# A change to a kernel

A Trainium2 kernel in Tile for eight cores. Each change is traced through the code before it is run; then its result is given, and at the end why.

## The inputs

From the reference program:

~~~python
kernel_name = 'mk_sandwich_d2_jaxref_r8_d471f6'
~~~

The reference program's inputs, by name, type and shape, before any split over the cores:

~~~text
L0_attn_x: bfloat16 [2, 1024, 128]
L0_attn_Wq: bfloat16 [128, 128]
L0_attn_Wk: bfloat16 [128, 128]
L0_attn_Wv: bfloat16 [128, 128]
L0_attn_Wproj: bfloat16 [128, 128]
L0_attn_bproj: bfloat16 [128]
L0_attn_Wpre: bfloat16 [128, 128]
L0_attn_bpre: bfloat16 [128]
L0_attn_pi: bfloat16 [1]
L0_ffn_router_weight: bfloat16 [8, 128]
L0_ffn_ff_pre_act_weight: bfloat16 [8, 512, 128]
L0_ffn_gate_weight: bfloat16 [8, 512, 128]
L0_ffn_ff_post_act_weight: bfloat16 [8, 128, 512]
L1_attn_Wq: bfloat16 [128, 128]
L1_attn_Wk: bfloat16 [32, 128]
L1_attn_Wv: bfloat16 [32, 128]
L1_attn_Wo: bfloat16 [128, 128]
L1_attn_E: bfloat16 [255, 8]
L1_ffn_fc1_A: bfloat16 [32, 128, 64]
L1_ffn_fc1_B: bfloat16 [32, 64, 512]
L1_ffn_fc2_A: bfloat16 [32, 512, 64]
L1_ffn_fc2_B: bfloat16 [32, 64, 128]
L1_ffn_fc1_logits: bfloat16 [32]
L1_ffn_fc2_logits: bfloat16 [32]
~~~

## The kernel

This version passes the check below.

~~~python
import numpy as np
import ml_dtypes
from concourse import mybir
import concourse.bass as bass
AF = mybir.ActivationFunctionType
OP = mybir.AluOpType
AX = mybir.AxisListType
f32 = mybir.dt.float32
bf = mybir.dt.bfloat16
ALL = ("core_a", "core_b", "hbm")
GROUPS = [list(range(8))]
RS8 = float(1.0 / np.sqrt(8.0))
def input_shard_spec():
    return {
        "L0_attn_x": ("core_a", ("core_b", "hbm"), None),
        "L0_ffn_ff_pre_act_weight": (ALL, None, None),
        "L0_ffn_gate_weight": (ALL, None, None),
        "L0_ffn_ff_post_act_weight": (ALL, None, None),
        "L1_ffn_fc1_B": (None, None, ALL),
        "L1_ffn_fc2_A": (None, ALL, None),
    }
def _consts():
    p = np.arange(128)
    cb = np.zeros((128, 144), np.float32)
    cb[:, :128] = np.eye(128)
    cb[:, 128:144] = (p[:, None] // 8) == np.arange(16)[None]
    ce = np.zeros((128, 1024), np.float32)
    v = np.arange(512)
    j = 254 - np.clip(v - 128, 0, 254)
    for half in range(2):
        ce[:, 512 * half:512 * (half + 1)] = (p[:, None] + 128 * half) == j[None]
    pc = np.zeros((8, 128, 8), np.float32)
    for r in range(8):
        qb = r % 4
        pc[r, :, 0] = qb == 0
        pc[r, :, 1] = qb != 0
        pc[r, :, 2] = qb == 3
        pc[r, :, 3] = qb != 3
        for rr in range(1, 4):
            pc[r, :, 4 + rr] = qb + rr >= 4
    return cb.astype(ml_dtypes.bfloat16), ce.astype(ml_dtypes.bfloat16), pc
def kernel(tc, ins, outs):
    nc = tc.nc
    out = outs[0]
    cbn, cen, pcn = _consts()
    cb_d = nc.inline_tensor(cbn, name="cst_bf")
    ce_d = nc.inline_tensor(cen, name="cst_e")
    pc_d = nc.inline_tensor(pcn, name="cst_core")
    idf_d = nc.inline_tensor(np.eye(128, dtype=np.float32), name="cst_idf")
    pid = nc.partition_id()
    qb = pid % 4
    bat = pid // 4
    slots = [None] + [bat * 4 + (qb + rr) % 4 for rr in range(1, 4)]
    with tc.sbuf_pool(name="sb", bufs=1) as sb, tc.psum_pool(name="ps", bufs=1) as ps, \
            tc.tile_pool(name="dr", bufs=1, space=bass.MemoryType.DRAM) as dr:
        def mm(dt=f32):
            n = 512 if dt == f32 else 1024
            return ps.tile([128, n], dt, name="mm", tag="mm", bufs=1)
        def big(dt=f32):
            n = 1024 if dt == f32 else 2048
            return ps.tile([128, n], dt, name="S", tag="S", bufs=3)
        def ob():
            return ps.tile([128, 512], f32, name="O", tag="O", bufs=1)
        def tmp(shape, dt, name, bufs=2):
            return sb.tile(shape, dt, name=name, tag=name, bufs=bufs)
        def gather(dst, src):
            with tc.collective(replica_groups=GROUPS, shared_outs=[dst], sems=1) as cc:
                (recv,) = cc.sems
                inc = cc.remote_dma_broadcast_einops(dst, src, remote_sem=recv, repeat="R p f -> S p R f")
                cc.wait_inc(recv, inc, acquire=[dst])
        X = sb.tile([128, 2, 128], bf, name="X")
        x = ins["L0_attn_x"]
        nc.sync.dma_start(out=X[:], in_=x[0].rearrange("(n p) c -> p n c", p=128))
        cb = sb.tile([128, 144], bf, name="cb")
        nc.scalar.dma_start(out=cb[:], in_=cb_d[:, :])
        ident = cb[:, 0:128]
        msk = cb[:, 128:144]
        W0 = {}
        for k, e in (("Wq", nc.sync), ("Wk", nc.scalar), ("Wpre", nc.sync), ("Wv", nc.scalar)):
            W0[k] = sb.tile([128, 128], bf, name="W0" + k)
            e.dma_start(out=W0[k][:], in_=ins["L0_attn_" + k][:, :])
        bpre_r = sb.tile([1, 128], bf, name="bpre_r")
        nc.sync.dma_start(out=bpre_r[:], in_=ins["L0_attn_bpre"][:].unsqueeze(0))
        pib = sb.tile([128, 1], bf, name="pib")
        nc.sync.dma_start(out=pib[:], in_=ins["L0_attn_pi"][:].partition_broadcast(128))
        EW = sb.tile([128, 3, 4, 128], bf, name="EW")
        for i, k in enumerate(("ff_pre_act_weight", "gate_weight")):
            nc.sync.dma_start(out=EW[:, i], in_=ins["L0_ffn_" + k][0].rearrange("(n p) c -> p n c", p=128))
        nc.sync.dma_start(out=EW[:, 2], in_=ins["L0_ffn_ff_post_act_weight"][0].rearrange("h (n c) -> h n c", n=4))
        W0["Wproj"] = sb.tile([128, 128], bf, name="W0Wproj")
        nc.sync.dma_start(out=W0["Wproj"][:], in_=ins["L0_attn_Wproj"][:, :])
        rw_s = sb.tile([8, 128], bf, name="rw_s")
        nc.sync.dma_start(out=rw_s[:], in_=ins["L0_ffn_router_weight"][:, :])
        pc = sb.tile([128, 8], f32, name="pc")
        nc.sync.dma_start(out=pc[:], in_=pc_d[bass.ds(pid, 1)].rearrange("a p c -> p (a c)"))
        brow = sb.tile([128, 128], bf, name="brow")
        idf = sb.tile([128, 128], f32, name="idf")
        L1w = {k: sb.tile([rows, 128], bf, name="L1" + k) for k, rows in (("Wq", 128), ("Wk", 32), ("Wv", 32), ("Wo", 128))}
        Es = sb.tile([128, 2, 8], bf, name="Es")
        ce = sb.tile([128, 1024], bf, name="ce")
        A1 = sb.tile([128, 32, 64], bf, name="A1")
        B1 = sb.tile([128, 16, 64], bf, name="B1")
        A2 = sb.tile([64, 32, 64], bf, name="A2")
        B2 = sb.tile([128, 16, 128], bf, name="B2")
        lg = sb.tile([128, 2, 32], bf, name="lg")
        def touch(dsts, src):
            for d in dsts:
                nc.gpsimd.tensor_copy(d, src)
        def loads_b(src):
            touch([brow[0:1, 0:1], idf[0:1, 0:1], ce[0:1, 0:1]] + [L1w[k][0:1, 0:1] for k in L1w], src)
            nc.sync.dma_start(out=brow[:], in_=ins["L0_attn_bproj"][:].partition_broadcast(128))
            nc.sync.dma_start(out=idf[:], in_=idf_d[:, :])
            for k in L1w:
                nc.sync.dma_start(out=L1w[k][:], in_=ins["L1_attn_" + k][:, :])
            nc.gpsimd.memset(Es[:], 0.0)
            nc.sync.dma_start(out=Es[:, 0], in_=ins["L1_attn_E"][0:128, :])
            nc.sync.dma_start(out=Es[0:127, 1], in_=ins["L1_attn_E"][128:255, :])
            nc.sync.dma_start(out=ce[:], in_=ce_d[:, :])
        def loads_c(src):
            touch([A1[0:1, 0, 0:1], B1[0:1, 0, 0:1], A2[0:1, 0, 0:1], B2[0:1, 0, 0:1], lg[0:1, 0, 0:1], lg[0:1, 1, 0:1]], src)
            for i in (1, 2):
                nc.sync.dma_start(out=lg[:, i - 1], in_=ins["L1_ffn_fc%d_logits" % i][:].partition_broadcast(128))
            nc.sync.dma_start(out=A1[:], in_=ins["L1_ffn_fc1_A"].rearrange("p i r -> i p r"))
            nc.sync.dma_start(out=B1[:], in_=ins["L1_ffn_fc1_B"].rearrange("(n a) r f -> (a r) n f", a=2))
            nc.sync.dma_start(out=A2[:], in_=ins["L1_ffn_fc2_A"].rearrange("p f r -> f p r"))
            nc.sync.dma_start(out=B2[:], in_=ins["L1_ffn_fc2_B"].rearrange("(n a) r f -> (a r) n f", a=2))
        nhalf = sb.tile([128, 2], f32, name="nhalf")
        nc.gpsimd.memset(nhalf[:], -0.5)
        warm = sb.tile([128, 512], bf, name="warm")
        nc.vector.memset(warm[:], 0.0)
        ones = sb.tile([1, 512], bf, name="ones")
        nc.gpsimd.memset(ones[:], 1.0)
        def rstd(var, n):
            ve = tmp([128, n], f32, "ve%d" % n, 3)
            nc.vector.tensor_scalar(ve[:], var, 1e-5, None, OP.add)
            rs = tmp([128, n], f32, "rs%d" % n, 3)
            nc.gpsimd.tensor_tensor(rs[:], ve[:], nhalf[:, 0:n], OP.pow)
            return rs
        def ln_stats(src):
            st = tmp([128, 6], f32, "st", 3)
            nc.vector.bn_stats(st[:], src)
            mv = tmp([128, 2], f32, "mv", 3)
            nc.vector.bn_aggr(mv[:], st[:])
            return mv[:, 0:1], rstd(mv[:, 1:2], 1)[:]
        def layernorm(dst, src):
            m, r = ln_stats(src)
            nc.vector.tensor_scalar(dst, src, m, r, OP.subtract, OP.mult)
        def ln_res_ln(y, res, x_new, x_ln):
            m, r = ln_stats(y)
            z = tmp([128, 128], f32, "z_res", 3)
            nc.vector.scalar_tensor_tensor(z[:], y, r, res, OP.mult, OP.add)
            layernorm(x_ln, z[:])
            mr = tmp([128, 1], f32, "mr", 3)
            nc.gpsimd.tensor_tensor(mr[:], m, r, OP.mult)
            nc.gpsimd.tensor_scalar(x_new, z[:], mr[:], None, OP.subtract)
        def adv(g, n=1):
            for _ in range(n):
                next(g, None)
        def drain(*gens):
            gens = list(gens)
            while gens:
                for g in list(gens):
                    try:
                        next(g)
                    except StopIteration:
                        gens.remove(g)
        def gseq(*gens):
            for g in gens:
                yield from g
        ET = mybir.EngineType
        ms = tc.manual_schedule(engines={ET.PE, ET.DVE, ET.Pool})
        ms.__enter__()
        def heat(dst, n):
            for _ in range(n):
                nc.tensor.matmul(dst, warm[:, 0:128], warm[:, 0:dst.shape[-1]], start=True, stop=True)
        wp = ob()
        heat(wp[:], 12)
        st = sb.tile([128, 2, 6], f32, name="st2")
        mv = sb.tile([128, 2, 2], f32, name="mv2")
        for t in range(2):
            nc.vector.bn_stats(st[:, t], X[:, t])
        for t in range(2):
            nc.vector.bn_aggr(mv[:, t], st[:, t])
        rs2 = rstd(mv[:, :, 1], 2)
        mskf = sb.tile([128, 16], f32, name="mskf")
        nc.vector.tensor_copy(mskf[:], msk)
        xn = sb.tile([128, 2, 128], bf, name="xn")
        for t in range(2):
            nc.vector.tensor_scalar(xn[:, t], X[:, t], mv[:, t, 0:1], rs2[:, t:t + 1], OP.subtract, OP.mult)
        xnT = sb.tile([128, 4, 256], bf, name="xnT")
        p = mm(bf)
        for t in range(2):
            nc.tensor.transpose(p[:, t * 128:(t + 1) * 128], xn[:, t], ident)
        heat(wp[:], 2)
        nc.vector.tensor_copy(xnT[:, 0], p[:, 0:256])
        xnA = sb.tile([128, 8, 256], bf, name="xnA")
        gather(xnA[:], xnT[:, 0])
        Va = sb.tile([128, 8, 16, 9], bf, name="Va0")
        nc.gpsimd.memset(Va[:, 0:2], 1.0)
        nc.gpsimd.memset(Va[:, 2:8], 1.0)
        pis = sb.tile([128, 1], f32, name="pis")
        kT = sb.tile([128, 4, 256], bf, name="kT0")
        preT = sb.tile([128, 4, 256], bf, name="preT")
        EL = sb.tile([128, 8, 256], bf, name="EL")
        qz = sb.tile([128, 16, 256], bf, name="qz0")
        qT = sb.tile([128, 256], bf, name="qT0")
        preqs = sb.tile([128, 256], bf, name="preqs")
        xno = sb.tile([128, 2, 128], f32, name="xno")
        resid = sb.tile([128, 2, 128], f32, name="resid")
        def qzb(quad, qt):
            for h in range(4 * quad, 4 * quad + 4):
                nc.vector.tensor_scalar(qz[:, h, qt * 128:(qt + 1) * 128], qT[:, qt * 128:(qt + 1) * 128], mskf[:, h:h + 1], None, OP.mult)
        def pre_mm(p, r):
            nc.tensor.matmul(p, bpre_r[:], ones[:, 0:256], start=True, stop=False)
            nc.tensor.matmul(p, W0["Wpre"][:], xnT[:, r], start=False, stop=True)
        def pre_act(p):
            th = tmp([128, 256], f32, "th", 2)
            nc.scalar.activation(th[:], p, AF.Tanh, scale=0.5)
            return th
        def pre_dve(p, th, r):
            nc.vector.scalar_tensor_tensor(preT[:, r], th[:], 1.0, p, OP.add, OP.mult)
        def v_mm(p, r):
            for t in range(2):
                nc.tensor.matmul(p[:, t * 128:(t + 1) * 128], xnT[:, r, t * 128:t * 128 + 128], W0["Wv"][:], start=True, stop=True)
        def v_dve(p, r):
            nc.vector.tensor_copy(Va[:, 2 * r:2 * r + 2, :, 0:8].rearrange("p n h d -> p (n h) d"), p[:, 0:256].rearrange("p (n d) -> p n d", d=8))
        def el_mm(p, r):
            for t in range(2):
                nc.tensor.matmul(p[:, t * 256:(t + 1) * 256], preT[:, r, t * 128:(t + 1) * 128], preT[:, 0], start=True, stop=True)
        def el_act(p, r):
            nc.scalar.activation(EL[:, 2 * r:2 * r + 2], p[:].rearrange("p (n q) -> p n q", n=2), AF.Exp, scale=pis[:])
        def rgen(r):
            nc.vector.tensor_copy(xnT[:, r:r + 1], xnA[:, bass.ds(slots[r], 1)])
            p = big()
            nc.tensor.matmul(p[:, 0:256], W0["Wk"][:], xnT[:, r], start=True, stop=True)
            pre_mm(p[:, 512:768], r)
            nc.vector.tensor_copy(kT[:, r], p[:, 0:256])
            yield
            th = pre_act(p[:, 512:768])
            pv = mm()
            v_mm(pv, r)
            yield
            pre_dve(p[:, 512:768], th, r)
            v_dve(pv, r)
            yield
            pe = mm()
            el_mm(pe, r)
            yield
            el_act(pe, r)
        pa = big()
        nc.tensor.matmul(pa[:, 0:256], W0["Wq"][:], xnT[:, 0], start=True, stop=True)
        nc.tensor.matmul(pa[:, 512:768], W0["Wk"][:], xnT[:, 0], start=True, stop=True)
        nc.vector.tensor_scalar(qT[:], pa[:, 0:256], RS8, None, OP.mult)
        nc.scalar.copy(kT[:, 0], pa[:, 512:768])
        pb_ = big()
        pre_mm(pb_[:, 0:256], 0)
        v_mm(pb_[:, 512:768], 0)
        heat(wp[:], 4)
        th0 = pre_act(pb_[:, 0:256])
        qzb(0, 0)
        WA = sb.tile([128, 8, 1536], bf, name="WA")
        rwT = sb.tile([128, 8], f32, name="rwT")
        def g_moe_w():
            WT = sb.tile([128, 3, 4, 128], bf, name="WTo")
            p = big(bf)
            for i in range(3):
                for c in range(4):
                    nc.tensor.transpose(p[:, (4 * i + c) * 128:(4 * i + c + 1) * 128], EW[:, i, c], ident)
                yield
                nc.vector.tensor_copy(WT[:, i], p[:, 512 * i:512 * i + 512].rearrange("p (n c) -> p n c", n=4))
            gather(WA[:], WT[:].rearrange("p a n c -> p (a n c)"))
        def g_router_w():
            p = mm(bf)
            nc.tensor.transpose(p[:, 0:8], rw_s[:], ident[0:8, 0:8])
            yield
            nc.vector.tensor_copy(rwT[:], p[:, 0:8])
        W1 = sb.tile([128, 4, 128], bf, name="W1")
        W2 = sb.tile([128, 4, 128], bf, name="W2")
        wse = []
        def g_l1ffn_lg():
            for i in range(2):
                mx = sb.tile([128, 1], f32, name="lmx%d" % i)
                nc.vector.reduce_max(mx[:], lg[:, i], AX.X)
                nmx = sb.tile([128, 1], f32, name="lnm%d" % i)
                nc.gpsimd.tensor_scalar(nmx[:], mx[:], -1.0, None, OP.mult)
                yield
                ex = sb.tile([128, 32], f32, name="lex%d" % i)
                sm = sb.tile([128, 1], f32, name="lsm%d" % i)
                nc.scalar.activation(ex[:], lg[:, i], AF.Exp, bias=nmx[:], accum_out=sm[:])
                yield
                rc = sb.tile([128, 1], f32, name="lrc%d" % i)
                nc.vector.reciprocal(rc[:], sm[:])
                w = sb.tile([128, 16], f32, name="lw%d" % i)
                e2 = ex[:].rearrange("p (n a) -> p n a", a=2)
                for a in range(2):
                    s = slice(64 * a, 64 * a + 64)
                    nc.gpsimd.tensor_scalar(w[s, :], e2[s, :, a], rc[s, :], None, OP.mult)
                wse.append(w)
                yield
        W12 = sb.tile([128, 8, 128], bf, name="W12")
        def g_l1ffn_w():
            A1T = sb.tile([128, 16, 128], bf, name="A1T")
            A2T = sb.tile([128, 16, 64], bf, name="A2T")
            for qr in range(2):
                p = mm(bf)
                for j in range(8):
                    blk = qr * 8 + j
                    nc.tensor.transpose(p[:, j * 128:(j + 1) * 128], A1[:, 2 * blk:2 * blk + 2].rearrange("p a r -> p (a r)"), ident)
                yield
                wb = wse[0][:, qr * 8:qr * 8 + 8].unsqueeze(2).to_broadcast([128, 8, 128])
                nc.vector.tensor_tensor(A1T[:, qr * 8:qr * 8 + 8], p[:].rearrange("p (n c) -> p n c", n=8), wb, OP.mult)
                yield
                yield
            p = mm(bf)
            for blk in range(16):
                nc.tensor.transpose(p[:, blk * 64:(blk + 1) * 64], A2[:, 2 * blk:2 * blk + 2].rearrange("p a r -> p (a r)"), ident[0:64, 0:64])
            yield
            wb = wse[1][:].unsqueeze(2).to_broadcast([128, 16, 64])
            nc.vector.tensor_tensor(A2T[:], p[:].rearrange("p (n c) -> p n c", n=16), wb, OP.mult)
            yield
            yield
            W12o = sb.tile([128, 128], bf, name="W12o")
            p = mm()
            for blk in range(16):
                nc.tensor.matmul(p[:, 0:64], A1T[:, blk], B1[:, blk], start=blk == 0, stop=blk == 15)
                if blk == 7:
                    yield
            for blk in range(16):
                nc.tensor.matmul(p[:, 64:128], B2[:, blk], A2T[:, blk], start=blk == 0, stop=blk == 15)
                if blk == 7:
                    yield
            yield
            nc.vector.tensor_copy(W12o[:], p[:, 0:128])
            gather(W12[:], W12o[:])
        def g_l1ffn_w2():
            nc.gpsimd.tensor_copy(W1[:].rearrange("p j (a f) -> p (j a) f", a=2), W12[:, :, 0:64])
            W2t = sb.tile([128, 4, 128], bf, name="W2t")
            nc.gpsimd.tensor_copy(W2t[:].rearrange("p j (a f) -> p (j a) f", a=2), W12[:, :, 64:128])
            yield
            yield
            yield
            p = mm(bf)
            for j in range(4):
                nc.tensor.transpose(p[:, j * 128:(j + 1) * 128], W2t[:, j], ident)
            yield
            nc.vector.tensor_copy(W2[:], p[:, 0:512].rearrange("p (n c) -> p n c", n=4))
        WT1 = {"Wk": sb.tile([128, 4, 32], bf, name="L1Tk"), "Wqp": sb.tile([128, 4, 4, 8], bf, name="L1Tqp"),
               "Wqr": sb.tile([128, 16, 16, 8], bf, name="L1Tqr"), "Wv": sb.tile([128, 32], bf, name="L1Tv"),
               "Wo": sb.tile([128, 128], bf, name="L1To")}
        T = sb.tile([128, 496], bf, name="T")
        Tm = sb.tile([128, 240], bf, name="Tm")
        Tp = sb.tile([128, 240], bf, name="Tp")
        efar = sb.tile([128, 4], f32, name="efar")
        def g_l1attn_T():
            p = mm()
            for half in range(2):
                nc.tensor.matmul(p[0:8, :], Es[:, half], ce[:, 512 * half:512 * (half + 1)], start=half == 0, stop=half == 1)
            yield
            exs = sb.tile([8, 512], bf, name="exs")
            nc.vector.tensor_copy(exs[:], p[0:8, :])
            exd = dr.tile([8, 512], bf, name="exd")
            nc.sync.dma_start(out=exd[:], in_=exs[:])
            for i in range(16):
                nc.sync.dma_start(out=T[8 * i:8 * i + 8, :], in_=exd[:, 15 - i:15 - i + 496])
        def g_l1attn_E():
            ef = sb.tile([128, 4], f32, name="ef")
            nc.gpsimd.tensor_copy(ef[:, 0:1], T[:, 495:496])
            nc.gpsimd.tensor_copy(ef[:, 1:2], T[:, 0:1])
            t0 = sb.tile([128, 2], f32, name="t0")
            nc.gpsimd.tensor_tensor(t0[:, 0:1], ef[:, 0:1], pc[:, 0:1], OP.mult)
            nc.gpsimd.tensor_tensor(t0[:, 1:2], ef[:, 1:2], pc[:, 2:3], OP.mult)
            nc.gpsimd.tensor_scalar(Tm[:], T[:, 0:240], pc[:, 1:2], t0[:, 0:1], OP.mult, OP.add)
            nc.gpsimd.tensor_scalar(Tp[:], T[:, 256:496], pc[:, 3:4], t0[:, 1:2], OP.mult, OP.add)
            df = sb.tile([128, 1], f32, name="df")
            nc.gpsimd.tensor_tensor(df[:], ef[:, 1:2], ef[:, 0:1], OP.subtract)
            nc.gpsimd.tensor_scalar(efar[:], pc[:, 4:8], df[:], ef[:, 0:1], OP.mult, OP.add)
            yield
        def g_l1attn_w():
            for k, n in (("Wq", 128), ("Wk", 32), ("Wv", 32), ("Wo", 128)):
                p = mm(bf)
                nc.tensor.transpose(p[:, 0:n], L1w[k][:], ident[0:n, 0:n])
                yield
                if k == "Wk":
                    nc.vector.tensor_copy(WT1[k][:], p[:, 0:32].unsqueeze(1).to_broadcast([128, 4, 32]))
                elif k == "Wq":
                    t = sb.tile([128, 128], bf, name="L1Tq")
                    nc.vector.tensor_scalar(t[:], p[:, 0:n], RS8, None, OP.mult)
                    t2 = WT1["Wqp"]
                    nc.gpsimd.tensor_copy(t2[:], t[:].rearrange("p (g a d) -> p a g d", g=4, a=4))
                    for a in range(4):
                        nc.gpsimd.tensor_copy(WT1["Wqr"][:, 4 * a:4 * a + 4], t2[:, a].unsqueeze(2).to_broadcast([128, 4, 16, 8]))
                else:
                    nc.vector.tensor_copy(WT1[k][:], p[:, 0:n])
                yield
        def run_steps(steps, fa={}, fm={}, fb={}, late=0):
            n = len(steps)
            Ss, Ps, due = {}, {}, {}
            Oc = {}
            def qk(i):
                q = steps[i]
                S = ps.tile([128, 2, 4, 128], f32, name="S", tag="S", bufs=3)
                qt, quad = q["qt"], q["quad"]
                if q["heat"]:
                    heat(S[:, 0].rearrange("p h q -> p (h q)"), q["heat"])
                for u, kt in enumerate(q["pr"]):
                    nb = q["near"](qt, kt) if q["near"] else None
                    nc.tensor.matmul(S[:, u], q["lhs"](qt, kt), q["qz"][:, 4 * quad:4 * quad + 4, qt * 128:(qt + 1) * 128],
                                     start=True, stop=True)
                    if nb is not None:
                        nb(S[:, u], quad)
                    if q["EL"] == "pe":
                        nc.tensor.matmul(S[:, u], preT[:, kt // 2, (kt % 2) * 128:(kt % 2) * 128 + 128],
                                         preqs[:, qt * 128:(qt + 1) * 128].unsqueeze(1).to_broadcast([128, 4, 128]),
                                         start=False, stop=True, skip_group_check=True)
                Ss[i] = S
            def av(i):
                q = steps[i]
                qt, quad = q["qt"], q["quad"]
                if q["first"]:
                    if qt in q["before"]:
                        q["before"][qt](Oc.get(qt - 1))
                    Oc[qt] = ob()[:, 0:144].rearrange("p (h d) -> p h d", d=9)
                P = Ps.pop(i)
                for u, kt in enumerate(q["pr"]):
                    for hq in range(4):
                        h = 4 * quad + hq
                        nc.tensor.matmul(Oc[qt][:, h], P[:, u, hq], q["v"](kt, h), start=q["first"] and u == 0 and hq == 0,
                                         stop=q["last"] and u == 1 and hq == 3, skip_group_check=True)
            nq = [0]
            Pq = {}
            def mul(i):
                q = steps[i]
                P = Pq.pop(i)
                P2 = tmp([128, 2, 4, 128], bf, "P2", 5)
                e = q["EL"][:, q["pr"][0]:q["pr"][0] + 2, q["qt"] * 128:(q["qt"] + 1) * 128]
                (nc.gpsimd if q["pool"] else nc.vector).tensor_tensor(P2[:], P[:], e.unsqueeze(2).to_broadcast([128, 2, 4, 128]), OP.mult)
                Ps[i] = P2
                due.setdefault(i + (4 if q["pool"] else 2), []).append(i)
            def upto(k):
                while nq[0] <= min(k, n - 1):
                    qk(nq[0])
                    nq[0] += 1
            upto(0 if late else 1)
            for i in range(n):
                for f in fa.get(i, ()):
                    f()
                if i >= late:
                    upto(i + 2)
                q = steps[i]
                P = tmp([128, 2, 4, 128], bf, "P", 5)
                nc.scalar.activation(P[:], Ss.pop(i)[:], AF.Exp)
                for f in fm.get(i, ()):
                    f()
                if i < late:
                    upto(i + 1)
                if q["EL"] is not None and q["EL"] != "pe":
                    Pq[i] = P
                else:
                    Ps[i] = P
                    due.setdefault(i + 1, []).append(i)
                if i - 1 in Pq:
                    mul(i - 1)
                for j in sorted(due.pop(i, ())):
                    av(j)
                for f in fb.get(i, ()):
                    f()
            for k in sorted(Pq):
                mul(k)
            for k in sorted(due):
                for j in sorted(due[k]):
                    av(j)
            return Oc
        x1 = sb.tile([128, 2, 128], f32, name="x1")
        x1lT = sb.tile([128, 2, 128], bf, name="x1lT")
        gw = sb.tile([128, 2, 8], f32, name="gw")
        def l0_norm(O):
            on = tmp([128, 16, 8], bf, "on")
            rec = tmp([128, 16], f32, "rec")
            nc.vector.reciprocal(rec[:], O[:, :, 8])
            nc.vector.tensor_tensor(on[:], O[:, :, 0:8], rec[:].unsqueeze(2).to_broadcast([128, 16, 8]), OP.mult)
            return on
        def g_ln_res_ln(y, res, x_new, x_ln):
            st = tmp([128, 6], f32, "st4", 4)
            nc.vector.bn_stats(st[:], y)
            mv = tmp([128, 2], f32, "mv4", 4)
            nc.vector.bn_aggr(mv[:], st[:])
            r = rstd(mv[:, 1:2], 1)[:]
            yield
            z = tmp([128, 128], f32, "z_res", 3)
            nc.vector.scalar_tensor_tensor(z[:], y, r, res, OP.mult, OP.add)
            st2 = tmp([128, 6], f32, "st4", 4)
            nc.vector.bn_stats(st2[:], z[:])
            mv2 = tmp([128, 2], f32, "mv4", 4)
            nc.vector.bn_aggr(mv2[:], st2[:])
            r2 = rstd(mv2[:, 1:2], 1)[:]
            mr = tmp([128, 1], f32, "mr", 3)
            nc.gpsimd.tensor_tensor(mr[:], mv[:, 0:1], r, OP.mult)
            nc.gpsimd.tensor_scalar(x_new, z[:], mr[:], None, OP.subtract)
            yield
            nc.vector.tensor_scalar(x_ln, z[:], mv2[:, 0:1], r2, OP.subtract, OP.mult)
        def g_l0_post(qt, on):
            p = mm(bf)
            nc.tensor.transpose(p[:, 0:128], on[:].rearrange("p h d -> p (h d)"), ident)
            yield
            onT = tmp([128, 128], bf, "onT")
            nc.vector.tensor_copy(onT[:], p[:, 0:128])
            yield
            p = mm()
            nc.tensor.matmul(p[:, 0:128], onT[:], W0["Wproj"][:], start=True, stop=True)
            yield
            y = tmp([128, 128], f32, "y")
            nc.vector.tensor_tensor(y[:], p[:, 0:128], resid[:, qt], OP.add)
            xl = tmp([128, 128], f32, "xl")
            yield from g_ln_res_ln(y[:], X[:, qt], x1[:, qt], xl[:])
            yield
            p = mm()
            nc.tensor.transpose(p[:, 0:128], xl[:], idf[:])
            yield
            xlT = tmp([128, 128], f32, "xlT")
            nc.vector.tensor_copy(xlT[:], p[:, 0:128])
            nc.vector.tensor_copy(x1lT[:, qt], p[:, 0:128])
            yield
            p = mm()
            nc.tensor.matmul(p[:, 0:8], xlT[:], rwT[:], start=True, stop=True)
            yield
            l = tmp([128, 8], f32, "l")
            nc.vector.tensor_copy(l[:], p[:, 0:8])
            t8 = tmp([128, 8], f32, "t8")
            nc.vector.max(t8[:], l[:])
            t9 = tmp([128, 8], f32, "t9")
            nc.vector.memset(t9[:], -3.0e38)
            nc.vector.tensor_copy(t9[:, 0:2], t8[:, 0:2])
            nb = tmp([128, 1], f32, "nb")
            nc.vector.tensor_scalar(nb[:], t8[:, 0:1], t8[:, 1:2], -0.5, OP.add, OP.mult)
            t = tmp([128, 8], f32, "tr")
            nc.scalar.activation(t[:], l[:], AF.Tanh, bias=nb[:])
            yield
            z = tmp([128, 8], f32, "z")
            nc.vector.match_replace(z[:], t9[:], l[:], -3.1e38)
            sel = tmp([128, 8], f32, "sel")
            nc.vector.tensor_tensor(sel[:], z[:], l[:], OP.not_equal)
            nc.vector.tensor_scalar(sel[:], sel[:], 0.5, None, OP.mult)
            nc.vector.scalar_tensor_tensor(gw[:, qt], t[:], 1.0, sel[:], OP.add, OP.mult)
        acc = sb.tile([128, 2, 128], f32, name="acc")
        def g_expert(qt, e):
            w = WA[:, e].rearrange("p (a n c) -> p a n c", a=3, n=4)
            P = big()
            pg, pp = P[:, 0:512], P[:, 512:1024]
            if qt == 0 and e < 4:
                heat(P[:, 0:512], 1)
            for c in range(4):
                nc.tensor.matmul(pg[:, c * 128:(c + 1) * 128], w[:, 1, c], x1lT[:, qt], start=True, stop=True)
            for c in range(4):
                nc.tensor.matmul(pp[:, c * 128:(c + 1) * 128], w[:, 0, c], x1lT[:, qt], start=True, stop=True)
            t = tmp([128, 512], f32, "tg", 3)
            h = tmp([128, 512], bf, "hg", 3)
            nc.scalar.activation(t[:], pg, AF.Silu)
            yield
            nc.vector.tensor_tensor(h[:], pp, t[:], OP.mult)
            yield
            pob = ob()
            po = pob[:, 0:128]
            nc.tensor.matmul(pob[:, 128:512], warm[:, 0:128], warm[:, 0:384], start=True, stop=True)
            for c in range(4):
                nc.tensor.matmul(po, h[:, c * 128:(c + 1) * 128], w[:, 2, c], start=c == 0, stop=c == 3)
            yield
            g = gw[:, qt, e:e + 1]
            if e == 0:
                nc.scalar.activation(acc[:, qt], po, AF.Copy, scale=g)
            elif e % 3 == 2:
                nc.vector.scalar_tensor_tensor(acc[:, qt], po, g, acc[:, qt], OP.mult, OP.add)
            else:
                t = tmp([128, 128], f32, "tacc", 3)
                nc.scalar.activation(t[:], po, AF.Copy, scale=g)
                nc.gpsimd.tensor_tensor(acc[:, qt], acc[:, qt], t[:], OP.add)
        def g_pipe(gens, lag):
            live = []
            gens = list(gens)
            k = 0
            while gens or live:
                if gens and k % lag == 0:
                    live.append(gens.pop(0))
                for g in list(live):
                    try:
                        next(g)
                    except StopIteration:
                        live.remove(g)
                k += 1
                yield
        ons = {}
        def mkstep0(i):
            qt, j = i // 16, i % 16
            pr, quad = j // 4, j % 4
            return dict(qt=qt, quad=quad, pr=(2 * pr, 2 * pr + 1), near=None, heat=(0, 2, 2, 1, 1, 1)[i] if i < 6 else 0, qz=qz, EL="pe" if j % 4 == 3 else EL,
                        lhs=lambda q_, kt: kT[:, kt // 2, (kt % 2) * 128:(kt % 2) * 128 + 128],
                        v=lambda kt, h: Va[:, kt, h], first=j == 0, last=j == 15,
                        before={1: lambda O: ons.__setitem__(0, l0_norm(O))},
                        pool=(j % 4 == 1 and j <= 10 and i > 1))
        def f_start():
            nc.vector.tensor_scalar(pis[:], pib[:], float(0.25 / np.sqrt(128.0)), None, OP.mult)
            pre_dve(pb_[:, 0:256], th0, 0)
            heat(wp[:], 3)
            pe = mm()
            el_mm(pe, 0)
            heat(wp[:], 2)
            el_act(pe, 0)
            qzb(1, 0)
            nc.vector.tensor_scalar(preqs[:], preT[:, 0], pis[:], None, OP.mult)
            v_dve(pb_[:, 512:768], 0)
        rg = {r: rgen(r) for r in range(1, 4)}
        gm = g_moe_w()
        gT = g_l1attn_T()
        gE = g_l1attn_E()
        post0 = None
        def A(g, n=1):
            return lambda: adv(g, n)
        def f_resid():
            for t in range(2):
                nc.gpsimd.tensor_scalar(xno[:, t], X[:, t], mv[:, t, 0:1], rs2[:, t:t + 1], OP.subtract, OP.mult)
            nc.gpsimd.tensor_tensor(resid[:], xno[:], brow[:].unsqueeze(1).to_broadcast([128, 2, 128]), OP.add)
        hold = {}
        def f_post0():
            hold["p0"] = g_l0_post(0, ons[0])
        def P0(n):
            return lambda: adv(hold["p0"], n)
        c0 = gseq(rg[1], rg[2], rg[3], g_router_w(), gT, g_l1attn_w())
        fa = {2: [A(c0)], 3: [A(c0)], 4: [A(c0, 2)], 5: [A(c0)], 6: [A(c0)], 7: [A(c0, 2)],
              9: [A(c0)], 10: [A(c0)], 11: [A(c0, 2)]}
        fm = {0: [f_start], 1: [lambda: qzb(2, 0)], 2: [lambda: qzb(3, 0)],
              4: [A(c0)], 8: [A(c0)], 12: [A(c0)]}
        fb = {2: [lambda: loads_b(xnT[0:1, 1, 0:1])], 9: [f_resid], 12: [lambda: loads_c(WA[0:1, 0, 0:1])]}
        for sidx in (3, 4, 5, 6, 7):
            fb.setdefault(sidx, []).append(A(gm))
        for qd in range(4):
            fb.setdefault(11 + qd, []).append(lambda qd=qd: qzb(qd, 1))
        for i in (13, 14, 15, 16, 17):
            fb.setdefault(i, []).append(A(c0, 1))
        for i in range(18, 22):
            fb.setdefault(i, []).append(A(c0, 2))
        fb.setdefault(21, []).append(f_post0)
        for i in range(21, 32):
            fb.setdefault(i, []).append(P0(1))
        gfl = g_l1ffn_lg()
        for i in range(24, 30):
            fb[i].append(A(gfl))
        fb[30].append(A(gE))
        Oc = run_steps([mkstep0(i) for i in range(32)], fa, fm, fb, late=3)
        on1 = l0_norm(Oc[1])
        drain(hold["p0"])
        heat(ob()[:], 5)
        drain(g_l0_post(1, on1), g_pipe([g_expert(0, e) for e in range(8)], 1))
        x2 = sb.tile([128, 2, 128], f32, name="x2")
        x2l = sb.tile([128, 2, 128], bf, name="x2l")
        x2T = sb.tile([128, 2, 128], bf, name="x2T")
        KVr = sb.tile([128, 4, 328], bf, name="KVr")
        KV = KVr[:, 0]
        nc.gpsimd.memset(KV[:, 256:328], 1.0)
        qz1 = sb.tile([128, 16, 256], bf, name="qz1")
        Qbd = sb.tile([128, 16, 256], bf, name="Qbd")
        def g_l1_in(qt):
            yield from g_ln_res_ln(acc[:, qt], x1[:, qt], x2[:, qt], x2l[:, qt])
            yield
            p = mm(bf)
            nc.tensor.transpose(p[:, 0:128], x2l[:, qt], ident)
            yield
            nc.vector.tensor_copy(x2T[:, qt], p[:, 0:128])
            yield
            p = mm()
            nc.tensor.matmul(p[:, 0:128], WT1["Wk"][:].rearrange("p a n -> p (a n)"), x2T[:, qt], start=True, stop=True)
            nc.tensor.matmul(p[:, 128:160], x2T[:, qt], WT1["Wv"][:], start=True, stop=True)
            yield
            nc.vector.tensor_copy(KV[:, qt * 128:qt * 128 + 128], p[:, 0:128])
            nc.vector.tensor_copy(KV[:, 256 + 36 * qt:292 + 36 * qt].rearrange("p (n d) -> p n d", d=9)[:, :, 0:8], p[:, 128:160].rearrange("p (n d) -> p n d", d=8))
        def g_l1_qz(qt, alloc):
            sl = slice(qt * 128, qt * 128 + 128)
            p = alloc()
            nc.tensor.matmul(p[:, 0:128], WT1["Wqp"][:].rearrange("p a g d -> p (a g d)"), x2T[:, qt], start=True, stop=True)
            yield
            qT1 = tmp([128, 128], bf, "qT1")
            nc.vector.tensor_copy(qT1[:], p[:, 0:128])
            for quad in range(4):
                for h in range(4 * quad, 4 * quad + 4):
                    nc.vector.tensor_scalar(qz1[:, h, sl], qT1[:], mskf[:, h:h + 1], None, OP.mult)
                yield
        def g_l1_qbd(qt, alloc):
            sl = slice(qt * 128, qt * 128 + 128)
            for quad in range(4):
                p = alloc()
                for j in range(4):
                    nc.tensor.matmul(p[:, j * 128:(j + 1) * 128], WT1["Wqr"][:, 4 * quad + j].rearrange("p i d -> p (i d)"), x2T[:, qt], start=True, stop=True)
                yield
                nc.vector.tensor_tensor(Qbd[:, 4 * quad:4 * quad + 4, sl].rearrange("p h (g i) -> p h g i", i=16),
                                        p[:, 0:512].rearrange("p (h g i) -> p h g i", h=4, i=16),
                                        msk.unsqueeze(1).unsqueeze(1).to_broadcast([128, 4, 8, 16]), OP.mult)
        drain(g_pipe([g_expert(1, e) for e in range(8)], 1), gseq(g_l1_in(0), g_l1_qz(0, mm)))
        nc.scalar.activation(tmp([128, 1], f32, "dume")[:], nhalf[:, 0:1], AF.Exp)
        lb0 = g_l1_qbd(0, mm)
        wp2 = ob()
        for _ in g_l1_in(1):
            heat(wp2[:], 3)
        adv(lb0, 2)
        KVa = sb.tile([128, 8, 328], bf, name="KVa")
        gather(KVa[:], KV)
        nearset = {0: {7: -1, 0: 0, 1: 1}, 1: {0: 0, 1: 1, 2: 2}}
        def near1(qt, kt):
            if kt not in nearset[qt]:
                return None
            r = nearset[qt][kt]
            def emit(Sk, quad):
                for gl in range(8):
                    gq = 8 * qt + gl
                    off = 128 * r - 16 * gq
                    if r == -1:
                        w = Tm[:, off + 240:off + 368]
                    elif r == 2:
                        w = Tp[:, off - 16:off + 112]
                    else:
                        w = T[:, off + 240:off + 368]
                    nc.tensor.matmul(Sk[:, :, gl * 16:(gl + 1) * 16], w, Qbd[:, 4 * quad:4 * quad + 4, gq * 16:(gq + 1) * 16],
                                     start=False, stop=True, skip_group_check=True)
            return emit
        kfar = sb.tile([128, 4, 256], bf, name="kfar")
        def lhs1(qt, kt):
            src = KVr if kt in nearset[qt] else kfar
            return src[:, kt // 2, (kt % 2) * 128:(kt % 2) * 128 + 128]
        def l1_norm(O):
            on = tmp([128, 4, 4, 8], bf, "on1")
            rec = tmp([128, 16], f32, "rec")
            nc.vector.reciprocal(rec[:], O[:, :, 8])
            nc.vector.tensor_tensor(on[:].rearrange("p g a d -> p a g d"), O[:, :, 0:8].rearrange("p (a g) d -> p a g d", a=4),
                                    rec[:].rearrange("p (a g) -> p a g", a=4).unsqueeze(3).to_broadcast([128, 4, 4, 8]), OP.mult)
            return on
        x3 = sb.tile([128, 2, 128], f32, name="x3")
        x3T = sb.tile([128, 2, 128], bf, name="x3T")
        def g_l1_post(qt, on, alloc):
            p = alloc(bf)
            nc.tensor.transpose(p[:, 0:128], on[:].rearrange("p g a d -> p (g a d)"), ident)
            yield
            onT = tmp([128, 128], bf, "onT")
            nc.vector.tensor_copy(onT[:], p[:, 0:128])
            yield
            p = alloc()
            nc.tensor.matmul(p[:, 0:128], onT[:], WT1["Wo"][:], start=True, stop=True)
            yield
            y = tmp([128, 128], f32, "y")
            nc.vector.tensor_copy(y[:], p[:, 0:128])
            xl = tmp([128, 128], bf, "xl3")
            yield from g_ln_res_ln(y[:], x2[:, qt], x3[:, qt], xl[:])
            yield
            p = alloc(bf)
            nc.tensor.transpose(p[:, 0:128], xl[:], ident)
            yield
            nc.vector.tensor_copy(x3T[:, qt], p[:, 0:128])
        seq = [[(0, q) for q in range(4)] + [(r, q) for q in range(4) for r in (1, 3, 2)],
               [(r, q) for q in range(4) for r in (0, 2, 1, 3)]]
        def mkstep1(i):
            qt, j = i // 16, i % 16
            pr, quad = seq[qt][j]
            return dict(qt=qt, quad=quad, pr=(2 * pr, 2 * pr + 1), near=near1, heat=0, qz=qz1, EL=None, lhs=lhs1,
                        v=lambda kt, h: KVr[:, kt // 2, 256 + 36 * (kt % 2) + 9 * (h % 4):256 + 36 * (kt % 2) + 9 * (h % 4) + 9],
                        first=j == 0, last=j == 15, before={1: lambda O: ons.__setitem__(2, l1_norm(O))}, pool=False)
        def f_remote(rr):
            nc.vector.tensor_copy(KVr[:, rr:rr + 1], KVa[:, bass.ds(slots[rr], 1)])
            nc.vector.tensor_scalar(kfar[:, rr], KVr[:, rr, 0:256], efar[:, rr:rr + 1], None, OP.add)
        lq1 = gseq(g_l1_qz(1, mm), g_l1_qbd(1, mm))
        gf = g_l1ffn_w()
        def f_post2():
            hold["p2"] = g_l1_post(0, ons[2], mm)
        fa = {3: [lambda: f_remote(1), lambda: f_remote(3), lambda: f_remote(2)]}
        fm = {0: [A(lb0)], 1: [A(lb0)], 2: [A(lb0)]}
        fb = {}
        for i in range(4, 14):
            fb.setdefault(i, []).append(A(lq1))
        for i in range(14, 31):
            fb.setdefault(i, []).append(A(gf, 1))
        p2_start = 27
        for i in range(p2_start, 32):
            fb.setdefault(i, []).append(lambda: adv(hold["p2"], 2))
        fb[p2_start].insert(0, f_post2)
        Oc = run_steps([mkstep1(i) for i in range(32)], fa, fm, fb, late=3)
        on1 = l1_norm(Oc[1])
        drain(hold["p2"])
        xo = sb.tile([128, 2, 128], bf, name="xo")
        ov = out.rearrange("b t c -> (b t) c").rearrange("(r n p) c -> n p r c", p=128, n=2)
        xall = sb.tile([128, 2, 8, 128], bf, name="xall")
        def g_ffn(qt):
            hT = tmp([128, 4, 128], bf, "hT")
            p = big()
            for j in range(4):
                nc.tensor.matmul(p[:, j * 128:(j + 1) * 128], W1[:, j], x3T[:, qt], start=True, stop=True)
            yield
            nc.scalar.activation(hT[:], p[:, 0:512].rearrange("p (n q) -> p n q", n=4), AF.Gelu_apprx_tanh)
            yield
            p = big()
            for c in range(4):
                nc.tensor.matmul(p[:, 0:128], hT[:, c], W2[:, c], start=c == 0, stop=c == 3)
            yield
            m, r = ln_stats(p[:, 0:128])
            yield
            yn = tmp([128, 128], f32, "yn")
            nc.vector.tensor_scalar(yn[:], p[:, 0:128], m, r, OP.subtract, OP.mult)
            nc.vector.tensor_tensor(xo[:, qt], yn[:], x3[:, qt], OP.add)
            yield
            gather(xall[:, qt], xo[:, qt])
            (nc.sync if qt == 0 else nc.scalar).dma_start(out=ov[qt], in_=xall[:, qt])
        def g_tail():
            yield from g_l1_post(1, on1, big)
            yield
            yield from g_ffn(1)
        drain(g_tail(), gseq(gf, g_l1ffn_w2(), g_ffn(0)))
        ms.__exit__(None, None, None)
~~~

## The check

Each version is built for the chip and then run in the instruction-level simulator with its race detector on. The run must end, and the outputs must be finite and agree with the reference within bounds. A version can fail by a data race, a semaphore race, a deadlock, NaN or inf, wrong values, a read of memory that it has not written, or a refusal by the build. The simulator fills memory that was never written with NaN and refuses most reads of bytes that still belong to an earlier tile. Tile gives a tile its slot at its first write; tiles of one tag take their slots in the order in which the code first writes them, while other ready work may be reordered; a deadlock over slots is found when the kernel is built.

## Change 1, to the kernel above

~~~diff
--- before.py
+++ after.py
@@ -168,7 +168,7 @@
             for g in gens:
                 yield from g
         ET = mybir.EngineType
-        ms = tc.manual_schedule(engines={ET.PE, ET.DVE, ET.Pool})
+        ms = tc.manual_schedule(engines={ET.PE, ET.DVE, ET.Pool, ET.Activation})
         ms.__enter__()
         def heat(dst, n):
             for _ in range(n):
@@ -808,4 +808,9 @@
             yield
             yield from g_ffn(1)
         drain(g_tail(), gseq(gf, g_l1ffn_w2(), g_ffn(0)))
+        n=0
+        for i in nc.cur_bb.bb.instructions:
+            if i.engine==ET.Activation:
+                print('ACTI',i.name,type(i).__name__,str(i)[:150]); n+=1
+                if n>24: break
         ms.__exit__(None, None, None)
~~~

### Trace

1. Hunk 1 adds `ET.Activation` to `tc.manual_schedule`, so ScalarE instructions keep the written order, as PE, DVE and Pool already did. No tile, shape or index changes, but slot releases that depend on ScalarE readers are affected, chiefly tag "S" (bufs=3), also "mm" and "O". Hunk 2 loops over `nc.cur_bb.bb.instructions` and prints up to 25 entries before `ms.__exit__`; it writes no tile.

2. Hunk 2: does rebinding `n` and `i` disturb anything? The `n` in `mm`, `big`, `heat` and `run_steps` is local, and no generator is advanced after `drain(g_tail(), ...)`. The attribute chain belongs to the builder and is not printed, so nothing is concluded from it. No device instruction is added.

3. Hunk 1, data dependences: any read in the written order follows its write, so a purely sequential order satisfies these. The danger is in slots: a first write can need a release whose reader is written later. PE is in order, so the "S" tag is run by hand.

4. Start: `pa`, `pb_` and S0 fill the three slots. At i=0 ScalarE has `copy(kT[:, 0])`, `pre_act(pb_)`, exp(0), `el_act(pe, 0)`. S1 then takes the slot of `pa`, whose readers are already issued. At i=1, exp(1) then S2. At i=2, `A(c0)` runs the first part of `rgen(1)`: p1 is allocated while only S2 is pending. Then exp(2) and S3. This closes.

5. Step i=3 (`late=3`, so `upto(i + 2)`): `A(c0)` emits `pre_act(p1)` and `v_mm`; `upto(5)` writes S4 and S5. Occupied in written order: p1, S3, S4, then S5 needs a fourth place. Is that a cycle? S5 can use the slot of S3 after exp(3). Ahead of exp(3) on ScalarE is `pre_act(p1)`, whose matmuls are on PE before S4. So exp(3) runs; this closes. `fb[3]` then has `A(gm)`: `p = big(bf)` in `g_moe_w`, called G here, with its first four transposes. G can take the slot of p1 after `pre_dve(p1)` at i=4, or of S4 after exp(4); neither needs later PE work.

6. Step i=4: `fa[4]` is `A(c0, 2)`: `pre_dve`/`v_dve` of r=1, then `el_mm`. `upto(6)` writes S6, using the remaining slot of p1 and S4. Then exp(4). Now p1, S3 and S4 are all released, and the three slots hold S5, G and S6.

7. `fm[4]` is `A(c0)`, the fifth advance of c0. `rgen(1)` has four yields, so this emits `el_act(pe, 1)`, ends it and starts `rgen(2)`: `p = big()`, called p2, with its first write `nc.tensor.matmul(p[:, 0:256], W0["Wk"][:], xnT[:, r], ...)`. It needs a slot from S5, G or S6.

8. Which can be released?
   - G: its readers are the copies `nc.vector.tensor_copy(WT[:, i], ...)`, the last at `fb[6]`, and its second and third transposes stand on PE at `fb[4]` and `fb[5]`, behind p2. PE is in order, so G cannot free first.
   - S5: its reader is exp(5).
   - S6: its reader is exp(6), behind exp(5).

9. Where does exp(5) stand on ScalarE? At i=5, `fa[5]` is `A(c0)`, which emits `th = pre_act(p[:, 512:768])` for p2 before `nc.scalar.activation(P[:], Ss.pop(i)[:], AF.Exp)`. The ScalarE order is now exp(4), `el_act(1)`, `pre_act(p2)`, exp(5). `pre_act(p2)` reads p2, which PE cannot write without a slot; the slot needs exp(5); exp(5) is held behind `pre_act(p2)`. The cycle is closed.

10. Does the old order escape it? With ScalarE outside the manual set, exp(5) depends only on S5 and a "P" slot (P(0) is read by `mul(0)` at i=1), so it could go ahead of `pre_act(p2)`, freeing S5. The added engine takes exactly that freedom away.

11. Other places: in `g_pipe` the older expert reads "O" before the next one writes it; the L1 run holds no foreign tile in "S"; the tail has two generators with one live "S" tile each. None adds an earlier fault.

12. The slot cycle at p2 does not depend on timing: three slots, three holders, no release ahead of the request. It precedes any simulated value and should show while the kernel is scheduled. The forecast is a deadlock found by the build.

Verdict before the run: it deadlocks (chance of passing: 4 in 100).

### Result

The version deadlocked.

~~~text
concourse.bass_interp.DeadlockException: Deadlock detected!
Tile S_376 (needed by I-377, InstMatmult from kernel.py::235) is waiting for a slot of tag 'S' (without tag= or offset=, a tile's tag is its name) of pool 'ps' (bufs=3); all of that tag's slots are held by S_342, S_359, S_369.
If the tiles on a line above must be live at the same time, raise bufs= for their tag or give some of them another tag.
Core 0, ins I-378, InstMatmult from kernel.py::214 deadlocked waiting for instruction I-377, InstMatmult from kernel.py::235 to start in instruction I-378
Core 0, ins I-379, InstMatmult from kernel.py::215 deadlocked waiting for instruction I-378, InstMatmult from kernel.py::214 to start in instruction I-379
Core 0, ins I-379, InstMatmult from kernel.py::215 deadlocked waiting for instruction I-377, InstMatmult from kernel.py::235 to start in instruction I-379
Core 0, ins I-380, InstTensorCopy from kernel.py::237 deadlocked waiting for instruction I-379, InstMatmult from kernel.py::215 to complete in instruction I-380
Core 0, ins I-380, InstTensorCopy from kernel.py::237 deadlocked waiting for instruction I-377, InstMatmult from kernel.py::235 to complete in instruction I-380
Core 0, ins I-381, InstMatmult from kernel.py::427 deadlocked waiting for instruction I-379, InstMatmult from kernel.py::215 to start in instruction I-381
Core 0, ins I-382, InstMatmult from kernel.py::427 deadlocked waiting for instruction I-381, InstMatmult from kernel.py::427 to start in instruction I-382
Core 0, ins I-383, InstMatmult from kernel.py::427 deadlocked waiting for instruction I-381, InstMatmult from kernel.py::427 to start in instruction I-383
Core 0, ins I-384, InstMatmult from kernel.py::427 deadlocked waiting for instruction I-381, InstMatmult from concourse/kernel
~~~

## Trying a fix

Step 9 of the trace names this fault: `S_376`, needed by `I-377` (line 235), is p2; `S_342`, `S_359`, `S_369` are, in creation order, S5, G, S6. `ET.Activation` set it off. exp(5) must precede `pre_act(p2)`, so that advance moves from `fa[5]` to `fm[5]`.

~~~diff
--- before.py
+++ after.py
@@ -625,8 +625,8 @@
             return lambda: adv(hold["p0"], n)
         c0 = gseq(rg[1], rg[2], rg[3], g_router_w(), gT, g_l1attn_w())
-        fa = {2: [A(c0)], 3: [A(c0)], 4: [A(c0, 2)], 5: [A(c0)], 6: [A(c0)], 7: [A(c0, 2)],
+        fa = {2: [A(c0)], 3: [A(c0)], 4: [A(c0, 2)], 6: [A(c0)], 7: [A(c0, 2)],
               9: [A(c0)], 10: [A(c0)], 11: [A(c0, 2)]}
         fm = {0: [f_start], 1: [lambda: qzb(2, 0)], 2: [lambda: qzb(3, 0)],
-              4: [A(c0)], 8: [A(c0)], 12: [A(c0)]}
+              4: [A(c0)], 5: [A(c0)], 8: [A(c0)], 12: [A(c0)]}
         fb = {2: [lambda: loads_b(xnT[0:1, 1, 0:1])], 9: [f_resid], 12: [lambda: loads_c(WA[0:1, 0, 0:1])]}
         for sidx in (3, 4, 5, 6, 7):
~~~

exp(5) now frees S5 for p2. S7 follows p2 on PE and can take the slot of S6 after exp(6), which needs no later PE work. At i=7, G is free before p3; S9 then uses exp(7), and S10 uses exp(8), already ahead of `pre_act(p3)`. The order of c0 and its data stays. The remaining risk is a hidden later cycle or the unproven print loop; neither shows in the recount. Chance of passing: 87 in 100.

The patched version passed the check.

The pass confirms that moving one `c0` advance behind exp(5) opens the cycle, that no second deadlock stood behind it, and that the print loop builds; the patched version was not run on a chip. The patch cures the fault and keeps all four engines in manual order. It gives up the early place of `pre_act` and `v_mm` of `rgen(2)`, now written after exp(5) and S7.

## Why change 1 failed

The deciding rule comes from the code and the message: a first write waits for a slot, and the release it needs must not stand, on an engine in manual order, behind an instruction that depends on the new tile. Before the change ScalarE was outside the manual set, so exp(5) could run ahead of `pre_act` and free S5 although it was written later.

On a chip. The build stops while the instructions are being ordered, so no program exists and nothing reaches a chip.

The trace in hindsight. The forecast of a deadlock was right, and by the real cause. Steps 7 to 9 decided it, and they hold on a recount: four yields per `rgen`, three slots, and the last copy of `g_moe_w` at `fb[6]`.

The message settles the tag, the waiting matmul and the three holders. It does not name the holders' origin, but the gaps between their numbers (17, 10 and 7) fit S5, the `g_moe_w` tile, S6 and the waiting tile. Step 11's survey of later phases was not tested by the failing run; the patched version keeps those phases as they were and passes, which agrees with it.

To carry over. When an engine is added to a manual schedule, replay each shared slot tag on paper and check that no release that a first write needs has to wait, through any engine held in written order, for an instruction that depends on the new tile.
